# Loading every distance tile by broadcast DMA instead of rebuilding half of them on TensorE, with new gates for loads and slot matmuls

A Trainium2 kernel in raw Bass, reviewed for correctness before it was run.

## The reference

~~~python
import numpy as np
import jax
import jax.numpy as jnp
def _softmax(x, axis=-1):
    return jax.nn.softmax(x, axis=axis)
def _gelu(x):
    return jax.nn.gelu(x, approximate=True)
def _silu(x):
    return jax.nn.silu(x)
def _sigmoid(x):
    return jax.nn.sigmoid(x)
def _layernorm(x, axis=-1, eps=1e-05):
    m = jnp.mean(x, axis=axis, keepdims=True)
    v = jnp.var(x, axis=axis, keepdims=True)
    return (x - m) / jnp.sqrt(v + eps)
def _scatter_add(tgt, idx, src, axis=0):
    return tgt.at[idx].add(src)
def _segment_sum(src, seg, n):
    return jax.ops.segment_sum(src, seg, n)
kernel_name = 'mk_adj_preln_d1_adj_r2_39692c'
def setup_inputs(seed: int=0):
    np.random.seed(seed)
    _w = jnp.asarray
    def _rec_inputs():
        import jax
        import jax.numpy as jnp
        _gk = jax.random.key(seed)
        x = -0.001547 + 1.001 * jax.random.normal(jax.random.fold_in(_gk, 1), (64, 128, 128), jnp.float32)
        _w = (1.0 + jnp.arange(128, dtype=jnp.float32)) ** (-0.5)
        _w = _w / _w.mean()
        _pij = jnp.clip(0.125 * _w[:, None] * _w[None, :], 0.0, 1.0)
        _a = jax.random.uniform(jax.random.fold_in(_gk, 2), (64, 128, 128)) < _pij
        _a = jnp.logical_or(_a, jnp.swapaxes(_a, -1, -2))
        _a = jnp.logical_or(_a, jnp.eye(128, dtype=bool))
        _af = _a.astype(jnp.float32)
        _af = _af * jax.random.uniform(jax.random.fold_in(_gk, 3), (64, 128, 128), jnp.float32, 0.05, 4.99997)
        adj = _af
        return (x, adj)
    x, adj = _rec_inputs()
    def _L0_gnn_setup():
        import jax, jax.numpy as jnp
        import numpy as np
        B, N, NAB, NF, NG = (8, 128, 128, 128, 64)
        CUTOFF = 5.0
        LN2 = float(np.log(2.0))
        def ssp(x):
            return jax.nn.softplus(x) - LN2
        key = jax.random.key(seed)
        ks = jax.random.split(key, 12)
        r = jax.random.normal(ks[0], (B, N, NAB), dtype=jnp.float32)
        e = jax.random.uniform(ks[1], (B, N, N), dtype=jnp.float32) * CUTOFF
        A = (jax.random.uniform(ks[2], (B, N, N)) < 0.3).astype(jnp.float32)
        s = 0.05
        W1 = jax.random.normal(ks[3], (NF, NG), dtype=jnp.float32) * s
        b1 = jnp.zeros((NF,), jnp.float32)
        W2 = jax.random.normal(ks[4], (NF, NF), dtype=jnp.float32) * s
        b2 = jnp.zeros((NF,), jnp.float32)
        Wa = jax.random.normal(ks[5], (NF, NAB), dtype=jnp.float32) * s
        Wd1 = jax.random.normal(ks[6], (NAB, NF), dtype=jnp.float32) * s
        bd1 = jnp.zeros((NAB,), jnp.float32)
        Wd2 = jax.random.normal(ks[7], (NAB, NAB), dtype=jnp.float32) * s
        bd2 = jnp.zeros((NAB,), jnp.float32)
        return {'r': r, 'e': e, 'A': A, 'W1': W1, 'b1': b1, 'W2': W2, 'b2': b2, 'Wa': Wa, 'Wd1': Wd1, 'bd1': bd1, 'Wd2': Wd2, 'bd2': bd2}
    _L0_gnn_all = _L0_gnn_setup()
    _L0_gnn_in = {k: v for k, v in _L0_gnn_all.items() if k in ('W1', 'b1', 'W2', 'b2', 'Wa', 'Wd1', 'bd1', 'Wd2', 'bd2')}
    del _L0_gnn_all
    return {'x': x, 'adj': adj, 'L0_gnn_W1': _L0_gnn_in['W1'], 'L0_gnn_b1': _L0_gnn_in['b1'], 'L0_gnn_W2': _L0_gnn_in['W2'], 'L0_gnn_b2': _L0_gnn_in['b2'], 'L0_gnn_Wa': _L0_gnn_in['Wa'], 'L0_gnn_Wd1': _L0_gnn_in['Wd1'], 'L0_gnn_bd1': _L0_gnn_in['bd1'], 'L0_gnn_Wd2': _L0_gnn_in['Wd2'], 'L0_gnn_bd2': _L0_gnn_in['bd2']}
def reference(x, adj, L0_gnn_W1, L0_gnn_b1, L0_gnn_W2, L0_gnn_b2, L0_gnn_Wa, L0_gnn_Wd1, L0_gnn_bd1, L0_gnn_Wd2, L0_gnn_bd2):
    import jax
    import jax.numpy as jnp
    def _L0_gnn_ref(r, e, A, W1, b1, W2, b2, Wa, Wd1, bd1, Wd2, bd2):
        import jax, jax.numpy as jnp
        import numpy as np
        B, N, NAB, NF, NG = (8, 128, 128, 128, 64)
        CUTOFF = 5.0
        LN2 = float(np.log(2.0))
        def ssp(x):
            return jax.nn.softplus(x) - LN2
        offsets = jnp.linspace(0.0, CUTOFF, NG, dtype=jnp.float32)
        width = offsets[1] - offsets[0]
        coeff = -0.5 / (width * width)
        diff = e[:, :, :, None] - offsets
        g = jnp.exp(coeff * diff * diff)
        h = ssp(jnp.einsum('bijg,fg->bijf', g, W1) + b1)
        Wf = jnp.einsum('bijf,gf->bijg', h, W2) + b2
        rf = jnp.einsum('bjd,fd->bjf', r, Wa)
        Am = A[:, :, :, None]
        Wf = Wf * Am
        y = jnp.einsum('bjf,bijf->bif', rf, Wf * Am)
        y = ssp(jnp.einsum('bif,df->bid', y, Wd1) + bd1)
        y = jnp.einsum('bid,ed->bie', y, Wd2) + bd2
        return y
    h = jnp.maximum(_layernorm(x, axis=-1), 0.0)
    x = x + _L0_gnn_ref(h, adj, adj, L0_gnn_W1, L0_gnn_b1, L0_gnn_W2, L0_gnn_b2, L0_gnn_Wa, L0_gnn_Wd1, L0_gnn_bd1, L0_gnn_Wd2, L0_gnn_bd2)
    return x
_drawn_inputs = setup_inputs
def setup_inputs(seed=0):
    import zlib
    import numpy as np
    out = dict(_drawn_inputs(seed))
    spreads = {'L0_gnn_b1': (0.0, 0.1),
     'L0_gnn_b2': (0.0, 0.1),
     'L0_gnn_bd1': (0.0, 0.346),
     'L0_gnn_bd2': (0.0, 0.1)}
    factors = {}
    for name, (base, spread) in spreads.items():
        noise = np.random.default_rng([zlib.crc32(name.encode()), seed]).standard_normal(out[name].shape)
        drawn = base * np.exp(spread * noise) if base else spread * noise
        out[name] = jnp.asarray(drawn.astype(out[name].dtype))
    for name, factor in factors.items():
        out[name] = (out[name] * factor).astype(out[name].dtype)
    return out
~~~

## The kernel before

This version passed the check below.

~~~python
import numpy as np
import concourse.bass as bass
from concourse import mybir
from contextlib import ExitStack
B, N, F, M = 64, 128, 128, 64
P = 128
ROWS_PER_TILE = 8
TILES = N // ROWS_PER_TILE
GROUPS = 4
ROWS = N // GROUPS
HALF = GROUPS * N
QUARTERS = 4
QT = TILES // QUARTERS
CUTOFF = 5.0
OFFSETS = np.arange(M, dtype=np.float32) * np.float32(CUTOFF / (M - 1))
WIDTH = OFFSETS[1] - OFFSETS[0]
COEFF = float(np.float32(-0.5) / (WIDTH * WIDTH))
LN2 = 0.6931471805599453
EXP_CEILING = 2.0 ** 60
SAFE_Z = 40.0
EPS = 1e-5
SLOT_Y, SLOT_HIDDEN, SLOT_X, SLOT_RF, SLOT_OUT = 2, 4, 10, 12, 14
SLOTS = [SLOT_Y, SLOT_HIDDEN, SLOT_X, SLOT_RF, SLOT_OUT]
STEP_STATS, STEP_NORM = 5, 7
STEP_EXP, STEP_CEILING, STEP_LN, STEP_SOFTPLUS = 5, 7, 9, 11
DIAG_STEP = ROWS + 1
PAIRS = TILES // 4
FIRST_SLOTS = 2
COLUMNS = {"neg_offsets": 1, "b1": 1, "bd1": 1, "w1": M, "w1_t": F, "identity": P, "wa_t": F, "w2_t": F,
           "wd1_t": F, "wd2_t": F, "b2": F, "bd2": F}
def gnn_kernel(nc, x_t, adj_t, dist_rows, weights, selectors, out_t):
    fp32 = mybir.dt.float32
    bf16 = mybir.dt.bfloat16
    fp32r = mybir.dt.float32r
    ALU = mybir.AluOpType
    ACT = mybir.ActivationFunctionType
    AX = mybir.AxisListType.X
    ctx = ExitStack()
    with ctx:
        def sb(name, shape, dt=fp32):
            return ctx.enter_context(nc.sbuf_tensor(name, shape, dt))
        def ps(name, shape):
            return ctx.enter_context(nc.psum_tensor(name, shape, fp32))
        def sem(name):
            return ctx.enter_context(nc.semaphore(name))
        weights_sb = sb("weights_sb", [P, sum(COLUMNS.values())])
        def columns_of(name):
            names = list(COLUMNS)
            first = sum(COLUMNS[other] for other in names[:names.index(name)])
            return weights_sb[:, first:first + COLUMNS[name]]
        offs_col = columns_of("neg_offsets")
        b1_col, bd1_col = columns_of("b1"), columns_of("bd1")
        w1_nat = columns_of("w1")
        w1_sb = columns_of("w1_t")
        ident = columns_of("identity")
        wa_sb, w2_sb = columns_of("wa_t"), columns_of("w2_t")
        wd1_sb, wd2_sb = columns_of("wd1_t"), columns_of("wd2_t")
        b2_all, bd2_all = columns_of("b2"), columns_of("bd2")
        w1_abs = sb("w1_abs", [P, M])
        w1_high = sb("w1_high", [P, F], fp32r)
        w1_low = sb("w1_low", [P, F], fp32r)
        b1_shift = sb("b1_shift", [P, 1])
        half_col = sb("half_col", [P, 1])
        power_col = sb("power_col", [P, 1])
        sel_sb = sb("sel_sb", [3 * ROWS, TILES // 2, P], bf16)
        z_bound = sb("z_bound", [P, 2])
        z_most = sb("z_most", [1, 1])
        z_safe = sb("z_safe", [1, 1], mybir.dt.int32)
        x_sb = sb("x_sb", [P, 2, F])
        adj_sb = sb("adj_sb", [P, 2, N])
        dist_in = sb("dist_in", [ROWS, 2, HALF])
        dist_rest = sb("dist_rest", [ROWS, HALF])
        dist_mid = sb("dist_mid", [ROWS, HALF], bf16)
        dist3 = sb("dist3", [3 * ROWS, 2, HALF], bf16)
        diag = sb("diag", [P, N * DIAG_STEP])
        stats = sb("stats", [P, 6])
        mean_var = sb("mean_var", [P, 2])
        var_eps = sb("var_eps", [P, 1])
        rstd = sb("rstd", [P, 1])
        xn = sb("xn", [P, F])
        xnt = sb("xnt", [P, N])
        rf = sb("rf", [P, 2, F])
        rf_b2 = sb("rf_b2", [P, F])
        x_bd2 = sb("x_bd2", [P, 4, F])
        y_sb = sb("y_sb", [P, F])
        yt = sb("yt", [P, N])
        zd = sb("zd", [P, N])
        soft_d = sb("soft_d", [P, N])
        hd = sb("hd", [P, N])
        out_sb = sb("out_sb", [P, F])
        dist_wide = sb("dist_wide", [P, PAIRS, 2, HALF])
        sq = sb("sq", [P, 2, HALF])
        gauss = sb("gauss", [P, 2, HALF])
        parts = sb("parts", [P, 2, 2, HALF], fp32r)
        soft = sb("soft", [P, 2, 2 * HALF])
        h = sb("h", [P, 2, 2 * HALF])
        msg = sb("msg", [P, 4, 2, HALF])
        z_ps = ps("z_ps", [P, 2, 2 * HALF])
        dist_ps = ps("dist_ps", [P, HALF])
        filt_ps = ps("filt_ps", [P, 2, HALF])
        y_ps = ps("y_ps", [P, HALF])
        slot_ps = dist_ps[:, 0:P]
        first_ps = filt_ps[:, 0, 0:P]
        bound_ps = filt_ps[0:1, 1, 0:P]
        weights_in = sem("weights_in")
        batch_in = sem("batch_in")
        cleared = sem("cleared")
        own_step = sem("own_step")
        bound_ready = sem("bound_ready")
        bound_row = sem("bound_row")
        flag_set = sem("flag_set")
        diag_zeroed = sem("diag_zeroed")
        diag_set = sem("diag_set")
        dist_split = sem("dist_split")
        wide_in = [sem(f"wide_in_{k}") for k in range(PAIRS)]
        dist_ready = sem("dist_ready")
        sq_done = sem("sq_done")
        gauss_done = sem("gauss_done")
        high_done = sem("high_done")
        parts_done = sem("parts_done")
        z_ready = sem("z_ready")
        exp_done = sem("exp_done")
        clamp_done = sem("clamp_done")
        ln_done = sem("ln_done")
        h_done = sem("h_done")
        filt_ready = sem("filt_ready")
        msg_done = sem("msg_done")
        summed = sem("summed")
        y_done = sem("y_done")
        slot_ready = sem("slot_ready")
        slot_done = sem("slot_done")
        mean_done = sem("mean_done")
        var_ready = sem("var_ready")
        rstd_done = sem("rstd_done")
        xn_done = sem("xn_done")
        rf_b2_done = sem("rf_b2_done")
        soft_d_exp = sem("soft_d_exp")
        soft_d_cut = sem("soft_d_cut")
        soft_d_ln = sem("soft_d_ln")
        hd_done = sem("hd_done")
        out_written = sem("out_written")
        FILT_CREDIT, MSG_CREDIT, Y_CREDIT, OUT_CREDIT = 2, 8, 1, 32
        def slot_count(b, slot):
            return FIRST_SLOTS + len(SLOTS) * b + SLOTS.index(slot) + 1
        block = ctx.enter_context(nc.Block())
        LOADS = 16 * 3
        @block.sync
        def _(sp):
            def load(b, buf):
                sp.dma_start(dist_in[:, buf, :], dist_rows[:, b, :]).then_inc(batch_in, 16)
                sp.dma_start(x_sb[:, buf, :], x_t[:, b, :]).then_inc(batch_in, 16)
                sp.dma_start(adj_sb[:, buf, :], adj_t[:, b, :]).then_inc(batch_in, 16)
            def load_wide(k, source):
                for u in range(2):
                    tile_rows = dist_rows[8 * k + u:8 * k + u + 5:4, source, :]
                    sp.dma_start(dist_wide[u * M:(u + 1) * M, k, :, :],
                                 tile_rows.partition_broadcast(M)).then_inc(wide_in[k], 16)
            def batch(b, loads, stores):
                for k in range(PAIRS):
                    sp.wait_ge(sq_done, TILES * b + 4 * k + 3)
                    load_wide(k, b + 1)
                    if k == 0 and loads:
                        sp.wait_ge(dist_split, b + 2)
                        load(b + 2, b % 2)
                if stores:
                    sp.wait_ge(slot_done, slot_count(b, SLOT_OUT))
                    sp.dma_start(out_t[:, b - 1, :], out_sb[:, :]).then_inc(out_written, 16)
            sp.sem_inc(out_written, OUT_CREDIT)
            load(0, 0)
            sp.dma_start(sel_sb[:, :, :], selectors).then_inc(weights_in, 16)
            sp.dma_start(weights_sb[:, :], weights).then_inc(weights_in, 16)
            for k in range(PAIRS):
                load_wide(k, 0)
            sp.wait_ge(batch_in, LOADS)
            load(1, 1)
            batch(0, True, False)
            with sp.Fori(1, B - 2) as b:
                batch(b, True, True)
            batch(B - 2, False, True)
            sp.wait_ge(sq_done, TILES * (B - 1) + 3)
            load_wide(0, B - 1)
            for b, count in ((B - 1, slot_count(B - 1, SLOT_OUT)), (B, slot_count(B, SLOT_HIDDEN) + 1)):
                sp.wait_ge(slot_done, count)
                sp.dma_start(out_t[:, b - 1, :], out_sb[:, :]).then_inc(out_written, 16)
            sp.wait_ge(out_written, OUT_CREDIT + 16 * B)
        WEIGHTS = 16 * 2
        @block.gpsimd
        def _(pool):
            def split(b, buf):
                src = dist_in[:, buf, :]
                nc.gpsimd.tensor_copy(dist3[0:ROWS, buf, :], src)
                pool.drain()
                nc.gpsimd.tensor_tensor(dist_rest[:, :], src, dist3[0:ROWS, buf, :], ALU.subtract)
                pool.drain()
                nc.gpsimd.tensor_copy(dist_mid[:, :], dist_rest[:, :])
                pool.drain()
                nc.gpsimd.tensor_copy(dist3[ROWS:2 * ROWS, buf, :], dist_mid[:, :])
                nc.gpsimd.tensor_tensor(dist3[2 * ROWS:3 * ROWS, buf, :], dist_rest[:, :], dist_mid[:, :],
                                        ALU.subtract)
                pool.drain().then_inc(dist_split, 1)
            def set_diag(b, q):
                r = ROWS // QUARTERS
                to = diag[:, :].rearrange("p (c r s) -> p c r s", c=GROUPS, r=ROWS)[:, :, q * r:(q + 1) * r, 0]
                a = adj_sb[:, b % 2, :].rearrange("p (c r) -> p c r", c=GROUPS)[:, :, q * r:(q + 1) * r]
                nc.gpsimd.tensor_tensor(to, a, a, ALU.mult).then_inc(diag_set, 1)
            def norm_help(b):
                nc.gpsimd.tensor_tensor(x_bd2[:, b % 4, :], x_sb[:, b % 2, :], bd2_all[:, :], ALU.add)
                pool.wait_ge(var_ready, b + 1)
                nc.gpsimd.tensor_tensor(rstd[:, :], var_eps[:, :], power_col[:, :], ALU.pow).then_inc(rstd_done, 1)
            def rf_by_b2(b, count):
                pool.wait_ge(slot_done, count)
                nc.gpsimd.tensor_tensor(rf_b2[:, :], rf[:, b % 2, :], b2_all[:, :], ALU.mult).then_inc(rf_b2_done, 1)
            nc.gpsimd.memset(diag[:, :], 0.0).then_inc(diag_zeroed, 1)
            pool.wait_ge(batch_in, LOADS)
            pool.wait_ge(weights_in, WEIGHTS)
            pool.wait_ge(cleared, 4)
            norm_help(0)
            pool.wait_ge(diag_zeroed, 1)
            for q in range(QUARTERS):
                set_diag(0, q)
            rf_by_b2(0, FIRST_SLOTS)
            with pool.Fori(0, B) as b:
                with pool.If(b < B - 1):
                    pool.wait_ge(batch_in, LOADS * (b + 2))
                    split(b + 1, (b + 1) % 2)
                with pool.Else():
                    pool.sem_inc(dist_split, 1)
                for q in range(QUARTERS):
                    if q == 1:
                        norm_help(b + 1)
                    if q == 3:
                        rf_by_b2(b + 1, slot_count(b, SLOT_RF))
                    pool.wait_ge(summed, MSG_CREDIT + 2 * TILES * b + 2 * QT * (q + 1))
                    set_diag(b + 1, q)
        @block.vector
        def _(dve):
            dve.sem_inc(msg_done, FILT_CREDIT)
            dve.sem_inc(y_done, Y_CREDIT)
            nc.vector.memset(y_sb[:, :], 0.0).then_inc(cleared, 1)
            nc.vector.memset(x_bd2[:, 3, :], 0.0).then_inc(cleared, 1)
            nc.vector.memset(power_col[:, :], -0.5).then_inc(cleared, 1)
            nc.vector.memset(half_col[:, :], 0.5).then_inc(cleared, 1)
            def norm_stats(b):
                nc.vector.bn_stats(stats[:, :], x_sb[:, b % 2, :])
                dve.drain()
                nc.vector.bn_aggr(mean_var[:, :], stats[:, :]).then_inc(mean_done, 1)
                dve.wait_ge(mean_done, b + 1)
                nc.vector.tensor_scalar(var_eps[:, :], mean_var[:, 1:2], EPS, None, ALU.add).then_inc(var_ready, 1)
            def normalise(b):
                dve.wait_ge(rstd_done, b + 1)
                nc.vector.tensor_scalar(xn[:, :], x_sb[:, b % 2, :], mean_var[:, 0:1], rstd[:, 0:1],
                                        ALU.subtract, ALU.mult).then_inc(xn_done, 1)
            def take_x(src, count):
                dve.wait_ge(slot_ready, count)
                nc.vector.tensor_scalar(xnt[:, :], src, 0.0, None, ALU.max).then_inc(slot_done, 1)
            def take_rf(b, src, count):
                dve.wait_ge(slot_ready, count)
                nc.vector.tensor_copy(rf[:, b % 2, :], src).then_inc(slot_done, 1)
            def take_y(count):
                dve.wait_ge(slot_ready, count)
                nc.vector.tensor_copy(yt[:, :], slot_ps).then_inc(slot_done, 1)
            def take_hidden(count):
                dve.wait_ge(slot_ready, count)
                nc.vector.tensor_scalar(zd[:, :], slot_ps, bd1_col[:, 0:1], None, ALU.add).then_inc(slot_done, 1)
            def cut_hidden(turn):
                dve.wait_ge(soft_d_exp, turn)
                nc.vector.tensor_scalar(soft_d[:, :], soft_d[:, :], EXP_CEILING, None, ALU.min).then_inc(soft_d_cut, 1)
            def softplus_hidden(turn):
                dve.wait_ge(soft_d_ln, turn)
                nc.vector.scalar_tensor_tensor(out=hd[:, :], in0=zd[:, :], scalar=-LN2, in1=soft_d[:, :],
                                               op0=ALU.add, op1=ALU.max).then_inc(hd_done, 1)
            def take_out(b, count, written):
                dve.wait_ge(slot_ready, count)
                dve.wait_ge(out_written, written)
                nc.vector.tensor_tensor(out_sb[:, :], slot_ps, x_bd2[:, b % 4, :], ALU.add).then_inc(slot_done, 1)
            def slot(b, n):
                if n == SLOT_Y:
                    take_y(slot_count(b, n))
                if n == SLOT_HIDDEN:
                    take_hidden(slot_count(b, n))
                if n == SLOT_X:
                    take_x(slot_ps, slot_count(b, n))
                if n == SLOT_RF:
                    take_rf(b + 1, slot_ps, slot_count(b, n))
                if n == SLOT_OUT:
                    take_out(b + 3, slot_count(b, n), 16 * b + 16)
            def between(b, n):
                if n == STEP_STATS:
                    dve.wait_ge(dist_split, b + 2)
                    norm_stats(b + 1)
                if n == STEP_NORM:
                    normalise(b + 1)
                if n == STEP_CEILING:
                    cut_hidden(b + 1)
                if n == STEP_SOFTPLUS:
                    softplus_hidden(b + 1)
            def clamp(tile, buf):
                dve.wait_ge(exp_done, tile + 1)
                nc.vector.tensor_scalar(soft[:, buf, :], soft[:, buf, :], EXP_CEILING, None, ALU.min).then_inc(clamp_done, 1)
            def split_high(tile, buf):
                dve.wait_ge(gauss_done, tile + 1)
                for u in range(2):
                    own_half = slice(u * M, (u + 1) * M)
                    nc.vector.tensor_copy(parts[own_half, buf, u, :], gauss[own_half, buf, :]).then_inc(high_done, 1)
            def split_low(tile, buf):
                for u in range(2):
                    own_half, other = slice(u * M, (u + 1) * M), slice((1 - u) * M, (2 - u) * M)
                    dve.wait_ge(high_done, 2 * tile + u + 1)
                    last = nc.vector.tensor_tensor(parts[other, buf, u, :], gauss[own_half, buf, :],
                                                   parts[own_half, buf, u, :].bitcast(fp32), ALU.subtract)
                last.then_inc(parts_done, 1)
            def messages(t, b, n):
                buf = n % 4
                slot(b, n)
                for u in range(2):
                    if u == 1:
                        split_high(t + 3, (n + 1) % 2)
                    dve.wait_ge(filt_ready, 2 * t + u + 1)
                    dve.wait_ge(summed, 2 * t + u + 1)
                    nc.vector.tensor_tensor(msg[:, buf, u, :].rearrange("p (c f) -> p c f", c=GROUPS),
                                            filt_ps[:, u, :].rearrange("p (c f) -> p c f", c=GROUPS),
                                            rf[:, b % 2, None, :].broadcast_to([P, GROUPS, F]),
                                            ALU.mult).then_inc(msg_done, 1)
            def take_sum(b):
                dve.wait_ge(summed, MSG_CREDIT + 2 * TILES * (b + 1))
                nc.vector.tensor_copy(y_sb[:, :], y_ps[:, 0:F]).then_inc(y_done, 1)
            steps = [0]
            def own(instruction):
                steps[0] += 1
                instruction.then_inc(own_step, 1)
                dve.wait_ge(own_step, steps[0])
            dve.wait_ge(batch_in, LOADS)
            src = dist_in[:, 0, :]
            own(nc.vector.tensor_copy(dist3[0:ROWS, 0, :], src))
            own(nc.vector.tensor_tensor(dist_rest[:, :], src, dist3[0:ROWS, 0, :], ALU.subtract))
            own(nc.vector.tensor_copy(dist_mid[:, :], dist_rest[:, :]))
            nc.vector.tensor_copy(dist3[ROWS:2 * ROWS, 0, :], dist_mid[:, :])
            nc.vector.tensor_tensor(dist3[2 * ROWS:3 * ROWS, 0, :], dist_rest[:, :], dist_mid[:, :],
                                    ALU.subtract)
            dve.drain().then_inc(dist_split, 1)
            norm_stats(0)
            dve.wait_ge(weights_in, WEIGHTS)
            own(nc.vector.tensor_copy(w1_high[:, :], w1_sb[:, :]))
            own(nc.vector.tensor_tensor(w1_low[:, :], w1_sb[:, :], w1_high[:, :].bitcast(fp32), ALU.subtract))
            own(nc.vector.scalar_tensor_tensor(out=w1_abs[:, :], in0=w1_nat[:, :], scalar=-1.0, in1=w1_nat[:, :],
                                               op0=ALU.mult, op1=ALU.max))
            own(nc.vector.scalar_tensor_tensor(out=z_bound[:, 1:2], in0=b1_col[:, :], scalar=-1.0, in1=b1_col[:, :],
                                               op0=ALU.mult, op1=ALU.max))
            own(nc.vector.tensor_reduce(z_bound[:, 0:1], w1_abs[:, :], AX, ALU.add))
            nc.vector.tensor_tensor(z_bound[:, 0:1], z_bound[:, 0:1], z_bound[:, 1:2], ALU.add).then_inc(bound_ready, 1)
            own(nc.vector.tensor_scalar(b1_shift[:, :], b1_col[:, :], -LN2, None, ALU.add))
            dve.wait_ge(bound_row, 1)
            own(nc.vector.tensor_reduce(z_most[:, :], bound_ps, AX, ALU.max))
            nc.vector.tensor_scalar(z_safe[:, :], z_most[:, :], SAFE_Z, None, ALU.is_le).then_inc(flag_set, 1)
            split_high(0, 0)
            split_low(0, 0)
            normalise(0)
            split_high(1, 1)
            split_low(1, 1)
            take_x(first_ps, 1)
            take_rf(0, first_ps, 2)
            dve.wait_ge(z_ready, 1)
            split_high(2, 0)
            split_low(2, 0)
            dve.wait_ge(flag_set, 1)
            safe = dve.value_load(z_safe[0:1, 0:1], min_val=0, max_val=1)
            with dve.If(safe > 0):
                with dve.Fori(0, B) as b:
                    for n in range(TILES):
                        t = b * TILES + n
                        messages(t, b, n)
                        split_low(t + 3, (n + 1) % 2)
                        between(b, n)
                    take_sum(b)
            with dve.Else():
                clamp(0, 0)
                with dve.Fori(0, B) as b:
                    for n in range(TILES):
                        t = b * TILES + n
                        buf = n % 2
                        dve.wait_ge(ln_done, t + 1)
                        nc.vector.scalar_tensor_tensor(out=h[:, buf, :], in0=z_ps[:, buf, :], scalar=b1_shift[:, 0:1],
                                                       in1=soft[:, buf, :], op0=ALU.add, op1=ALU.max).then_inc(h_done, 1)
                        clamp(t + 1, 1 - buf)
                        messages(t, b, n)
                        split_low(t + 3, 1 - buf)
                        between(b, n)
                    take_sum(b)
            take_y(slot_count(B, SLOT_Y))
            take_hidden(slot_count(B, SLOT_HIDDEN))
            cut_hidden(B + 1)
            softplus_hidden(B + 1)
            take_out(B - 1, slot_count(B, SLOT_HIDDEN) + 1, 16 * B + 16)
        @block.scalar
        def _(act):
            def square(b, n):
                if n % 2 == 0:
                    k = n % TILES // 4
                    act.wait_ge(wide_in[k], 32 * (b + n // TILES + 1))
                    distances = dist_wide[:, k, n // 2 % 2, :]
                else:
                    act.wait_ge(dist_ready, TILES // 2 * b + (n + 1) // 2)
                    distances = dist_ps[:, :]
                nc.scalar.activation(sq[:, n % 2, :], distances, ACT.Square, bias=offs_col[:, 0:1]).then_inc(sq_done, 1)
            def gaussians(tile, buf):
                act.wait_ge(sq_done, tile + 1)
                nc.scalar.activation(gauss[:, buf, :], sq[:, buf, :], ACT.Exp, scale=COEFF).then_inc(gauss_done, 1)
            def exp_z(tile, buf):
                act.wait_ge(z_ready, tile + 1)
                nc.scalar.activation(soft[:, buf, :], z_ps[:, buf, :], ACT.Exp, bias=b1_col[:, 0:1]).then_inc(exp_done, 1)
            def exp_hidden(count):
                act.wait_ge(slot_done, count)
                nc.scalar.activation(soft_d[:, :], zd[:, :], ACT.Exp).then_inc(soft_d_exp, 1)
            def ln_hidden(turn):
                act.wait_ge(soft_d_cut, turn)
                nc.scalar.activation(soft_d[:, :], soft_d[:, :], ACT.Ln, bias=half_col[:, 0:1],
                                     scale=0.5).then_inc(soft_d_ln, 1)
            def between(b, n):
                if n == STEP_EXP:
                    exp_hidden(slot_count(b, SLOT_HIDDEN))
                if n == STEP_LN:
                    ln_hidden(b + 1)
            nc.scalar.preload_act_table_set("natural_log_exp_and_others")
            act.wait_ge(cleared, 4)
            act.wait_ge(weights_in, WEIGHTS)
            square(0, 0)
            gaussians(0, 0)
            square(0, 1)
            gaussians(1, 1)
            act.wait_ge(parts_done, 1)
            square(0, 2)
            gaussians(2, 0)
            act.wait_ge(flag_set, 1)
            safe = act.value_load(z_safe[0:1, 0:1], min_val=0, max_val=1)
            exp_z(0, 0)
            with act.If(safe > 0):
                with act.Fori(0, B) as b:
                    for n in range(TILES):
                        t = b * TILES + n
                        buf = n % 2
                        act.wait_ge(exp_done, t + 1)
                        nc.scalar.activation(h[:, buf, :], soft[:, buf, :], ACT.Ln, bias=half_col[:, 0:1],
                                             scale=0.5).then_inc(h_done, 1)
                        square(b, n + 3)
                        exp_z(t + 1, 1 - buf)
                        gaussians(t + 3, 1 - buf)
                        between(b, n)
            with act.Else():
                with act.Fori(0, B) as b:
                    for n in range(TILES):
                        t = b * TILES + n
                        buf = n % 2
                        act.wait_ge(clamp_done, t + 1)
                        nc.scalar.activation(soft[:, buf, :], soft[:, buf, :], ACT.Ln, bias=half_col[:, 0:1],
                                             scale=0.5).then_inc(ln_done, 1)
                        square(b, n + 3)
                        exp_z(t + 1, 1 - buf)
                        gaussians(t + 3, 1 - buf)
                        between(b, n)
            exp_hidden(slot_count(B, SLOT_HIDDEN))
            ln_hidden(B + 1)
        @block.tensor
        def _(pe):
            def broadcast(tile, n, parity):
                nc.tensor.matmul(dist_ps[:, :], sel_sb[:, n // 2, :], dist3[:, parity, :], start=True, stop=True).then_inc(dist_ready, 1)
            def filter1(tile, buf):
                pe.wait_ge(parts_done, tile + 1)
                for w, first in ((w1_high, True), (w1_low, False)):
                    for u in range(2):
                        last = nc.tensor.matmul(z_ps[:, buf, u * HALF:(u + 1) * HALF], w[:, :], parts[:, buf, u, :],
                                                start=first, stop=not first)
                last.then_inc(z_ready, 1)
            def filter2(t, b, n, buf):
                pe.wait_ge(h_done, t + 1)
                for u in range(2):
                    if u == 1 and n % 2 == 1:
                        if n - 1 in SLOTS:
                            pe.wait_ge(slot_done, slot_count(b, n - 1))
                        else:
                            pe.wait_ge(sq_done, t + 3)
                        if n + 4 == TILES + 1:
                            pe.wait_ge(dist_split, b + 2)
                        broadcast(t + 4, (n + 4) % TILES, (b + (n + 4) // TILES) % 2)
                    pe.wait_ge(msg_done, 2 * t + u + 1)
                    for c in range(GROUPS):
                        k = u * HALF + c * N
                        last = nc.tensor.matmul(filt_ps[:, u, c * F:(c + 1) * F], h[:, buf, k:k + N], w2_sb[:, :],
                                                start=True, stop=True)
                    last.then_inc(filt_ready, 1)
            def start_sum(b):
                pe.wait_ge(y_done, Y_CREDIT + b)
                pe.wait_ge(rf_b2_done, b + 1)
                pe.wait_ge(diag_set, QUARTERS * (b + 1))
                nc.tensor.matmul(y_ps[:, 0:F], diag[:, 0:N * DIAG_STEP:DIAG_STEP], rf_b2[:, :], start=True, stop=False)
            def add_up(t, n):
                for u in range(2):
                    pe.wait_ge(msg_done, FILT_CREDIT + 2 * t + u + 1)
                    row = 2 * n + u
                    for c in range(GROUPS):
                        columns = c * ROWS * DIAG_STEP + row * ROWS
                        last = nc.tensor.matmul(y_ps[c * ROWS:c * ROWS + row + 1, 0:F],
                                                diag[:, columns:columns + row + 1],
                                                msg[:, n % 4, u, c * F:(c + 1) * F],
                                                start=False, stop=row == ROWS - 1)
                    last.then_inc(summed, 1)
            def transpose_y():
                nc.tensor.transpose(slot_ps, y_sb[:, :], ident[:, :]).then_inc(slot_ready, 1)
            def hidden(count):
                pe.wait_ge(slot_done, count)
                nc.tensor.matmul(slot_ps, wd1_sb[:, :], yt[:, :], start=True, stop=True).then_inc(slot_ready, 1)
            def transpose_x(b, to):
                pe.wait_ge(xn_done, b + 1)
                nc.tensor.transpose(to, xn[:, :], ident[:, :]).then_inc(slot_ready, 1)
            def project(to, count):
                pe.wait_ge(slot_done, count)
                nc.tensor.matmul(to, xnt[:, :], wa_sb[:, :], start=True, stop=True).then_inc(slot_ready, 1)
            def output(turn):
                pe.wait_ge(hd_done, turn)
                nc.tensor.matmul(slot_ps, hd[:, :], wd2_sb[:, :], start=True, stop=True).then_inc(slot_ready, 1)
            def slot(b, n):
                if n == SLOT_Y:
                    pe.wait_ge(y_done, Y_CREDIT + b)
                    transpose_y()
                if n == SLOT_HIDDEN:
                    hidden(slot_count(b, SLOT_Y))
                if n == SLOT_X:
                    transpose_x(b + 1, slot_ps)
                if n == SLOT_RF:
                    project(slot_ps, slot_count(b, SLOT_X))
                if n == SLOT_OUT:
                    output(b + 1)
            pe.sem_inc(summed, MSG_CREDIT)
            pe.wait_ge(cleared, 4)
            pe.wait_ge(weights_in, WEIGHTS)
            pe.wait_ge(dist_split, 1)
            broadcast(1, 1, 0)
            pe.wait_ge(bound_ready, 1)
            nc.tensor.matmul(bound_ps, z_bound[:, 0:1], ident[:, :], start=True, stop=True).then_inc(bound_row, 1)
            filter1(0, 0)
            transpose_x(0, first_ps)
            filter1(1, 1)
            project(first_ps, 1)
            pe.wait_ge(sq_done, 2)
            broadcast(3, 3, 0)
            pe.wait_ge(slot_done, FIRST_SLOTS)
            pe.wait_ge(flag_set, 1)
            with pe.Fori(0, B) as b:
                for n in range(TILES):
                    t = b * TILES + n
                    buf = n % 2
                    if n in SLOTS:
                        pe.wait_ge(sq_done, t + 4)
                        slot(b, n)
                    filter2(t, b, n, buf)
                    filter1(t + 2, buf)
                    if n == 1:
                        start_sum(b)
                    if n % 2 == 1:
                        add_up(t - 1, n - 1)
                        add_up(t, n)
            pe.wait_ge(y_done, Y_CREDIT + B)
            transpose_y()
            hidden(slot_count(B, SLOT_Y))
            pe.wait_ge(slot_done, slot_count(B, SLOT_HIDDEN))
            output(B + 1)
def kernel(x, adj, L0_gnn_W1, L0_gnn_b1, L0_gnn_W2, L0_gnn_b2, L0_gnn_Wa, L0_gnn_Wd1, L0_gnn_bd1, L0_gnn_Wd2, L0_gnn_bd2):
    import ml_dtypes
    import concourse.bacc as bacc
    from concourse.bass_utils import run_bass_kernel_spmd
    rows = adj.reshape(B, GROUPS, ROWS, N).transpose(2, 0, 1, 3).reshape(ROWS, B, HALF)
    sel = np.zeros((3, ROWS, TILES, 2, M), np.float32)
    for r in range(ROWS):
        sel[:, r, r // 2, r % 2, :] = 1.0
    parts = {
        "neg_offsets": np.tile(-OFFSETS, 2).reshape(P, 1), "b1": L0_gnn_b1.reshape(P, 1), "bd1": L0_gnn_bd1.reshape(P, 1),
        "w1": L0_gnn_W1, "w1_t": np.tile(L0_gnn_W1.T, (2, 1)), "identity": np.eye(P, dtype=np.float32),
        "wa_t": L0_gnn_Wa.T, "w2_t": L0_gnn_W2.T, "wd1_t": L0_gnn_Wd1.T, "wd2_t": L0_gnn_Wd2.T,
        "b2": np.tile(L0_gnn_b2, (P, 1)), "bd2": np.tile(L0_gnn_bd2, (P, 1)),
    }
    arrays = {
        "x_t": x.transpose(1, 0, 2), "adj_t": adj.transpose(2, 0, 1), "dist_rows": rows,
        "weights": np.concatenate([parts[name] for name in COLUMNS], axis=1),
        "selectors": sel[:, :, 1::2].reshape(3 * ROWS, TILES // 2, P).astype(ml_dtypes.bfloat16),
    }
    arrays = {k: np.ascontiguousarray(v) for k, v in arrays.items()}
    nc = bacc.Bacc("TRN2", target_bir_lowering=False, num_devices=1)
    args = [nc.dram_tensor(k, v.shape, mybir.dt.from_np(v.dtype), kind="ExternalInput").ap() for k, v in arrays.items()]
    out_t = nc.dram_tensor("out_t", (P, B, F), mybir.dt.float32, kind="ExternalOutput").ap()
    gnn_kernel(nc, *args, out_t)
    got = run_bass_kernel_spmd(nc, [arrays], core_ids=[0]).results[0]["out_t"]
    return np.ascontiguousarray(got.transpose(1, 0, 2))
~~~

## The change

All sixteen distance tiles of a batch now come straight from DRAM by partition-broadcast DMA. The bf16 three-way split, the selector matmuls and the shared distance PSUM bank go away. Tiles are loaded in four quarters, each refilled for the next batch once ScalarE has squared its last tile. The small per-batch matmuls get their own `slot_ps` tensor, gated only by `slot_done`, and the x/adj loads are released by `diag_set` instead of `dist_split`.

~~~diff
--- before.py
+++ after.py
@@ -23,13 +23,12 @@
 SLOTS = [SLOT_Y, SLOT_HIDDEN, SLOT_X, SLOT_RF, SLOT_OUT]
 STEP_STATS, STEP_NORM = 5, 7
 STEP_EXP, STEP_CEILING, STEP_LN, STEP_SOFTPLUS = 5, 7, 9, 11
 DIAG_STEP = ROWS + 1
-PAIRS = TILES // 4
 FIRST_SLOTS = 2
 COLUMNS = {"neg_offsets": 1, "b1": 1, "bd1": 1, "w1": M, "w1_t": F, "identity": P, "wa_t": F, "w2_t": F,
            "wd1_t": F, "wd2_t": F, "b2": F, "bd2": F}
-def gnn_kernel(nc, x_t, adj_t, dist_rows, weights, selectors, out_t):
+def gnn_kernel(nc, x_t, adj_t, dist_rows, weights, out_t):
     fp32 = mybir.dt.float32
     bf16 = mybir.dt.bfloat16
     fp32r = mybir.dt.float32r
     ALU = mybir.AluOpType
@@ -61,18 +60,13 @@
         w1_low = sb("w1_low", [P, F], fp32r)
         b1_shift = sb("b1_shift", [P, 1])
         half_col = sb("half_col", [P, 1])
         power_col = sb("power_col", [P, 1])
-        sel_sb = sb("sel_sb", [3 * ROWS, TILES // 2, P], bf16)
         z_bound = sb("z_bound", [P, 2])
         z_most = sb("z_most", [1, 1])
         z_safe = sb("z_safe", [1, 1], mybir.dt.int32)
         x_sb = sb("x_sb", [P, 2, F])
         adj_sb = sb("adj_sb", [P, 2, N])
-        dist_in = sb("dist_in", [ROWS, 2, HALF])
-        dist_rest = sb("dist_rest", [ROWS, HALF])
-        dist_mid = sb("dist_mid", [ROWS, HALF], bf16)
-        dist3 = sb("dist3", [3 * ROWS, 2, HALF], bf16)
         diag = sb("diag", [P, N * DIAG_STEP])
         stats = sb("stats", [P, 6])
         mean_var = sb("mean_var", [P, 2])
         var_eps = sb("var_eps", [P, 1])
@@ -87,20 +81,19 @@
         zd = sb("zd", [P, N])
         soft_d = sb("soft_d", [P, N])
         hd = sb("hd", [P, N])
         out_sb = sb("out_sb", [P, F])
-        dist_wide = sb("dist_wide", [P, PAIRS, 2, HALF])
+        dist_wide = sb("dist_wide", [P, QUARTERS, QT, HALF])
         sq = sb("sq", [P, 2, HALF])
         gauss = sb("gauss", [P, 2, HALF])
         parts = sb("parts", [P, 2, 2, HALF], fp32r)
         soft = sb("soft", [P, 2, 2 * HALF])
         h = sb("h", [P, 2, 2 * HALF])
         msg = sb("msg", [P, 4, 2, HALF])
         z_ps = ps("z_ps", [P, 2, 2 * HALF])
-        dist_ps = ps("dist_ps", [P, HALF])
+        slot_ps = ps("slot_ps", [P, P])
         filt_ps = ps("filt_ps", [P, 2, HALF])
         y_ps = ps("y_ps", [P, HALF])
-        slot_ps = dist_ps[:, 0:P]
         first_ps = filt_ps[:, 0, 0:P]
         bound_ps = filt_ps[0:1, 1, 0:P]
         weights_in = sem("weights_in")
         batch_in = sem("batch_in")
@@ -110,11 +103,9 @@
         bound_row = sem("bound_row")
         flag_set = sem("flag_set")
         diag_zeroed = sem("diag_zeroed")
         diag_set = sem("diag_set")
-        dist_split = sem("dist_split")
-        wide_in = [sem(f"wide_in_{k}") for k in range(PAIRS)]
-        dist_ready = sem("dist_ready")
+        wide_in = [sem(f"wide_in_{k}") for k in range(QUARTERS)]
         sq_done = sem("sq_done")
         gauss_done = sem("gauss_done")
         high_done = sem("high_done")
         parts_done = sem("parts_done")
@@ -142,63 +133,50 @@
         FILT_CREDIT, MSG_CREDIT, Y_CREDIT, OUT_CREDIT = 2, 8, 1, 32
         def slot_count(b, slot):
             return FIRST_SLOTS + len(SLOTS) * b + SLOTS.index(slot) + 1
         block = ctx.enter_context(nc.Block())
-        LOADS = 16 * 3
+        LOADS = 16 * 2
         @block.sync
         def _(sp):
             def load(b, buf):
-                sp.dma_start(dist_in[:, buf, :], dist_rows[:, b, :]).then_inc(batch_in, 16)
                 sp.dma_start(x_sb[:, buf, :], x_t[:, b, :]).then_inc(batch_in, 16)
                 sp.dma_start(adj_sb[:, buf, :], adj_t[:, b, :]).then_inc(batch_in, 16)
             def load_wide(k, source):
                 for u in range(2):
-                    tile_rows = dist_rows[8 * k + u:8 * k + u + 5:4, source, :]
+                    rows = dist_rows[2 * QT * k + u:2 * QT * (k + 1):2, source, :]
                     sp.dma_start(dist_wide[u * M:(u + 1) * M, k, :, :],
-                                 tile_rows.partition_broadcast(M)).then_inc(wide_in[k], 16)
-            def batch(b, loads, stores):
-                for k in range(PAIRS):
-                    sp.wait_ge(sq_done, TILES * b + 4 * k + 3)
+                                 rows.partition_broadcast(M)).then_inc(wide_in[k], 16)
+            def batch(b, following, stores):
+                for k in range(QUARTERS):
+                    sp.wait_ge(sq_done, TILES * b + QT * (k + 1))
                     load_wide(k, b + 1)
-                    if k == 0 and loads:
-                        sp.wait_ge(dist_split, b + 2)
-                        load(b + 2, b % 2)
+                    if k == 1:
+                        sp.wait_ge(diag_set, QUARTERS * (b + 1) + 1)
+                        load(following, b % 2)
                 if stores:
                     sp.wait_ge(slot_done, slot_count(b, SLOT_OUT))
                     sp.dma_start(out_t[:, b - 1, :], out_sb[:, :]).then_inc(out_written, 16)
             sp.sem_inc(out_written, OUT_CREDIT)
+            load_wide(0, 0)
             load(0, 0)
-            sp.dma_start(sel_sb[:, :, :], selectors).then_inc(weights_in, 16)
             sp.dma_start(weights_sb[:, :], weights).then_inc(weights_in, 16)
-            for k in range(PAIRS):
+            for k in range(1, QUARTERS):
                 load_wide(k, 0)
             sp.wait_ge(batch_in, LOADS)
             load(1, 1)
-            batch(0, True, False)
+            batch(0, 2, False)
             with sp.Fori(1, B - 2) as b:
-                batch(b, True, True)
-            batch(B - 2, False, True)
-            sp.wait_ge(sq_done, TILES * (B - 1) + 3)
+                batch(b, b + 2, True)
+            batch(B - 2, B - 1, True)
+            sp.wait_ge(sq_done, TILES * (B - 1) + QT)
             load_wide(0, B - 1)
             for b, count in ((B - 1, slot_count(B - 1, SLOT_OUT)), (B, slot_count(B, SLOT_HIDDEN) + 1)):
                 sp.wait_ge(slot_done, count)
                 sp.dma_start(out_t[:, b - 1, :], out_sb[:, :]).then_inc(out_written, 16)
             sp.wait_ge(out_written, OUT_CREDIT + 16 * B)
-        WEIGHTS = 16 * 2
+        WEIGHTS = 16
         @block.gpsimd
         def _(pool):
-            def split(b, buf):
-                src = dist_in[:, buf, :]
-                nc.gpsimd.tensor_copy(dist3[0:ROWS, buf, :], src)
-                pool.drain()
-                nc.gpsimd.tensor_tensor(dist_rest[:, :], src, dist3[0:ROWS, buf, :], ALU.subtract)
-                pool.drain()
-                nc.gpsimd.tensor_copy(dist_mid[:, :], dist_rest[:, :])
-                pool.drain()
-                nc.gpsimd.tensor_copy(dist3[ROWS:2 * ROWS, buf, :], dist_mid[:, :])
-                nc.gpsimd.tensor_tensor(dist3[2 * ROWS:3 * ROWS, buf, :], dist_rest[:, :], dist_mid[:, :],
-                                        ALU.subtract)
-                pool.drain().then_inc(dist_split, 1)
             def set_diag(b, q):
                 r = ROWS // QUARTERS
                 to = diag[:, :].rearrange("p (c r s) -> p c r s", c=GROUPS, r=ROWS)[:, :, q * r:(q + 1) * r, 0]
                 a = adj_sb[:, b % 2, :].rearrange("p (c r) -> p c r", c=GROUPS)[:, :, q * r:(q + 1) * r]
@@ -219,13 +197,9 @@
             for q in range(QUARTERS):
                 set_diag(0, q)
             rf_by_b2(0, FIRST_SLOTS)
             with pool.Fori(0, B) as b:
-                with pool.If(b < B - 1):
-                    pool.wait_ge(batch_in, LOADS * (b + 2))
-                    split(b + 1, (b + 1) % 2)
-                with pool.Else():
-                    pool.sem_inc(dist_split, 1)
+                pool.wait_ge(batch_in, LOADS * (b + 2))
                 for q in range(QUARTERS):
                     if q == 1:
                         norm_help(b + 1)
                     if q == 3:
@@ -257,12 +231,12 @@
                 dve.wait_ge(slot_ready, count)
                 nc.vector.tensor_copy(rf[:, b % 2, :], src).then_inc(slot_done, 1)
             def take_y(count):
                 dve.wait_ge(slot_ready, count)
-                nc.vector.tensor_copy(yt[:, :], slot_ps).then_inc(slot_done, 1)
+                nc.vector.tensor_copy(yt[:, :], slot_ps[:, :]).then_inc(slot_done, 1)
             def take_hidden(count):
                 dve.wait_ge(slot_ready, count)
-                nc.vector.tensor_scalar(zd[:, :], slot_ps, bd1_col[:, 0:1], None, ALU.add).then_inc(slot_done, 1)
+                nc.vector.tensor_scalar(zd[:, :], slot_ps[:, :], bd1_col[:, 0:1], None, ALU.add).then_inc(slot_done, 1)
             def cut_hidden(turn):
                 dve.wait_ge(soft_d_exp, turn)
                 nc.vector.tensor_scalar(soft_d[:, :], soft_d[:, :], EXP_CEILING, None, ALU.min).then_inc(soft_d_cut, 1)
             def softplus_hidden(turn):
@@ -271,23 +245,23 @@
                                                op0=ALU.add, op1=ALU.max).then_inc(hd_done, 1)
             def take_out(b, count, written):
                 dve.wait_ge(slot_ready, count)
                 dve.wait_ge(out_written, written)
-                nc.vector.tensor_tensor(out_sb[:, :], slot_ps, x_bd2[:, b % 4, :], ALU.add).then_inc(slot_done, 1)
+                nc.vector.tensor_tensor(out_sb[:, :], slot_ps[:, :], x_bd2[:, b % 4, :], ALU.add).then_inc(slot_done, 1)
             def slot(b, n):
                 if n == SLOT_Y:
                     take_y(slot_count(b, n))
                 if n == SLOT_HIDDEN:
                     take_hidden(slot_count(b, n))
                 if n == SLOT_X:
-                    take_x(slot_ps, slot_count(b, n))
+                    take_x(slot_ps[:, :], slot_count(b, n))
                 if n == SLOT_RF:
-                    take_rf(b + 1, slot_ps, slot_count(b, n))
+                    take_rf(b + 1, slot_ps[:, :], slot_count(b, n))
                 if n == SLOT_OUT:
                     take_out(b + 3, slot_count(b, n), 16 * b + 16)
             def between(b, n):
                 if n == STEP_STATS:
-                    dve.wait_ge(dist_split, b + 2)
+                    dve.wait_ge(batch_in, LOADS * (b + 2))
                     norm_stats(b + 1)
                 if n == STEP_NORM:
                     normalise(b + 1)
                 if n == STEP_CEILING:
@@ -329,16 +303,8 @@
                 steps[0] += 1
                 instruction.then_inc(own_step, 1)
                 dve.wait_ge(own_step, steps[0])
             dve.wait_ge(batch_in, LOADS)
-            src = dist_in[:, 0, :]
-            own(nc.vector.tensor_copy(dist3[0:ROWS, 0, :], src))
-            own(nc.vector.tensor_tensor(dist_rest[:, :], src, dist3[0:ROWS, 0, :], ALU.subtract))
-            own(nc.vector.tensor_copy(dist_mid[:, :], dist_rest[:, :]))
-            nc.vector.tensor_copy(dist3[ROWS:2 * ROWS, 0, :], dist_mid[:, :])
-            nc.vector.tensor_tensor(dist3[2 * ROWS:3 * ROWS, 0, :], dist_rest[:, :], dist_mid[:, :],
-                                    ALU.subtract)
-            dve.drain().then_inc(dist_split, 1)
             norm_stats(0)
             dve.wait_ge(weights_in, WEIGHTS)
             own(nc.vector.tensor_copy(w1_high[:, :], w1_sb[:, :]))
             own(nc.vector.tensor_tensor(w1_low[:, :], w1_sb[:, :], w1_high[:, :].bitcast(fp32), ALU.subtract))
@@ -393,16 +359,12 @@
             take_out(B - 1, slot_count(B, SLOT_HIDDEN) + 1, 16 * B + 16)
         @block.scalar
         def _(act):
             def square(b, n):
-                if n % 2 == 0:
-                    k = n % TILES // 4
-                    act.wait_ge(wide_in[k], 32 * (b + n // TILES + 1))
-                    distances = dist_wide[:, k, n // 2 % 2, :]
-                else:
-                    act.wait_ge(dist_ready, TILES // 2 * b + (n + 1) // 2)
-                    distances = dist_ps[:, :]
-                nc.scalar.activation(sq[:, n % 2, :], distances, ACT.Square, bias=offs_col[:, 0:1]).then_inc(sq_done, 1)
+                k = n % TILES // QT
+                act.wait_ge(wide_in[k], 32 * (b + n // TILES + 1))
+                nc.scalar.activation(sq[:, n % 2, :], dist_wide[:, k, n % QT, :], ACT.Square,
+                                     bias=offs_col[:, 0:1]).then_inc(sq_done, 1)
             def gaussians(tile, buf):
                 act.wait_ge(sq_done, tile + 1)
                 nc.scalar.activation(gauss[:, buf, :], sq[:, buf, :], ACT.Exp, scale=COEFF).then_inc(gauss_done, 1)
             def exp_z(tile, buf):
@@ -460,28 +422,18 @@
             exp_hidden(slot_count(B, SLOT_HIDDEN))
             ln_hidden(B + 1)
         @block.tensor
         def _(pe):
-            def broadcast(tile, n, parity):
-                nc.tensor.matmul(dist_ps[:, :], sel_sb[:, n // 2, :], dist3[:, parity, :], start=True, stop=True).then_inc(dist_ready, 1)
             def filter1(tile, buf):
                 pe.wait_ge(parts_done, tile + 1)
                 for w, first in ((w1_high, True), (w1_low, False)):
                     for u in range(2):
                         last = nc.tensor.matmul(z_ps[:, buf, u * HALF:(u + 1) * HALF], w[:, :], parts[:, buf, u, :],
                                                 start=first, stop=not first)
                 last.then_inc(z_ready, 1)
-            def filter2(t, b, n, buf):
+            def filter2(t, buf):
                 pe.wait_ge(h_done, t + 1)
                 for u in range(2):
-                    if u == 1 and n % 2 == 1:
-                        if n - 1 in SLOTS:
-                            pe.wait_ge(slot_done, slot_count(b, n - 1))
-                        else:
-                            pe.wait_ge(sq_done, t + 3)
-                        if n + 4 == TILES + 1:
-                            pe.wait_ge(dist_split, b + 2)
-                        broadcast(t + 4, (n + 4) % TILES, (b + (n + 4) // TILES) % 2)
                     pe.wait_ge(msg_done, 2 * t + u + 1)
                     for c in range(GROUPS):
                         k = u * HALF + c * N
                         last = nc.tensor.matmul(filt_ps[:, u, c * F:(c + 1) * F], h[:, buf, k:k + N], w2_sb[:, :],
@@ -503,75 +455,67 @@
                                                 msg[:, n % 4, u, c * F:(c + 1) * F],
                                                 start=False, stop=row == ROWS - 1)
                     last.then_inc(summed, 1)
             def transpose_y():
-                nc.tensor.transpose(slot_ps, y_sb[:, :], ident[:, :]).then_inc(slot_ready, 1)
-            def hidden(count):
-                pe.wait_ge(slot_done, count)
-                nc.tensor.matmul(slot_ps, wd1_sb[:, :], yt[:, :], start=True, stop=True).then_inc(slot_ready, 1)
+                nc.tensor.transpose(slot_ps[:, :], y_sb[:, :], ident[:, :]).then_inc(slot_ready, 1)
+            def hidden():
+                nc.tensor.matmul(slot_ps[:, :], wd1_sb[:, :], yt[:, :], start=True, stop=True).then_inc(slot_ready, 1)
             def transpose_x(b, to):
                 pe.wait_ge(xn_done, b + 1)
                 nc.tensor.transpose(to, xn[:, :], ident[:, :]).then_inc(slot_ready, 1)
-            def project(to, count):
-                pe.wait_ge(slot_done, count)
+            def project(to):
                 nc.tensor.matmul(to, xnt[:, :], wa_sb[:, :], start=True, stop=True).then_inc(slot_ready, 1)
             def output(turn):
                 pe.wait_ge(hd_done, turn)
-                nc.tensor.matmul(slot_ps, hd[:, :], wd2_sb[:, :], start=True, stop=True).then_inc(slot_ready, 1)
+                nc.tensor.matmul(slot_ps[:, :], hd[:, :], wd2_sb[:, :], start=True, stop=True).then_inc(slot_ready, 1)
             def slot(b, n):
+                if n in SLOTS:
+                    pe.wait_ge(slot_done, slot_count(b, n) - 1)
                 if n == SLOT_Y:
                     pe.wait_ge(y_done, Y_CREDIT + b)
                     transpose_y()
                 if n == SLOT_HIDDEN:
-                    hidden(slot_count(b, SLOT_Y))
+                    hidden()
                 if n == SLOT_X:
-                    transpose_x(b + 1, slot_ps)
+                    transpose_x(b + 1, slot_ps[:, :])
                 if n == SLOT_RF:
-                    project(slot_ps, slot_count(b, SLOT_X))
+                    project(slot_ps[:, :])
                 if n == SLOT_OUT:
                     output(b + 1)
             pe.sem_inc(summed, MSG_CREDIT)
             pe.wait_ge(cleared, 4)
             pe.wait_ge(weights_in, WEIGHTS)
-            pe.wait_ge(dist_split, 1)
-            broadcast(1, 1, 0)
             pe.wait_ge(bound_ready, 1)
             nc.tensor.matmul(bound_ps, z_bound[:, 0:1], ident[:, :], start=True, stop=True).then_inc(bound_row, 1)
             filter1(0, 0)
             transpose_x(0, first_ps)
             filter1(1, 1)
-            project(first_ps, 1)
-            pe.wait_ge(sq_done, 2)
-            broadcast(3, 3, 0)
+            pe.wait_ge(slot_done, 1)
+            project(first_ps)
             pe.wait_ge(slot_done, FIRST_SLOTS)
             pe.wait_ge(flag_set, 1)
             with pe.Fori(0, B) as b:
                 for n in range(TILES):
                     t = b * TILES + n
                     buf = n % 2
-                    if n in SLOTS:
-                        pe.wait_ge(sq_done, t + 4)
-                        slot(b, n)
-                    filter2(t, b, n, buf)
+                    slot(b, n)
+                    filter2(t, buf)
                     filter1(t + 2, buf)
                     if n == 1:
                         start_sum(b)
                     if n % 2 == 1:
                         add_up(t - 1, n - 1)
                         add_up(t, n)
             pe.wait_ge(y_done, Y_CREDIT + B)
             transpose_y()
-            hidden(slot_count(B, SLOT_Y))
+            pe.wait_ge(slot_done, slot_count(B, SLOT_Y))
+            hidden()
             pe.wait_ge(slot_done, slot_count(B, SLOT_HIDDEN))
             output(B + 1)
 def kernel(x, adj, L0_gnn_W1, L0_gnn_b1, L0_gnn_W2, L0_gnn_b2, L0_gnn_Wa, L0_gnn_Wd1, L0_gnn_bd1, L0_gnn_Wd2, L0_gnn_bd2):
-    import ml_dtypes
     import concourse.bacc as bacc
     from concourse.bass_utils import run_bass_kernel_spmd
     rows = adj.reshape(B, GROUPS, ROWS, N).transpose(2, 0, 1, 3).reshape(ROWS, B, HALF)
-    sel = np.zeros((3, ROWS, TILES, 2, M), np.float32)
-    for r in range(ROWS):
-        sel[:, r, r // 2, r % 2, :] = 1.0
     parts = {
         "neg_offsets": np.tile(-OFFSETS, 2).reshape(P, 1), "b1": L0_gnn_b1.reshape(P, 1), "bd1": L0_gnn_bd1.reshape(P, 1),
         "w1": L0_gnn_W1, "w1_t": np.tile(L0_gnn_W1.T, (2, 1)), "identity": np.eye(P, dtype=np.float32),
         "wa_t": L0_gnn_Wa.T, "w2_t": L0_gnn_W2.T, "wd1_t": L0_gnn_Wd1.T, "wd2_t": L0_gnn_Wd2.T,
@@ -579,9 +523,8 @@
     }
     arrays = {
         "x_t": x.transpose(1, 0, 2), "adj_t": adj.transpose(2, 0, 1), "dist_rows": rows,
         "weights": np.concatenate([parts[name] for name in COLUMNS], axis=1),
-        "selectors": sel[:, :, 1::2].reshape(3 * ROWS, TILES // 2, P).astype(ml_dtypes.bfloat16),
     }
     arrays = {k: np.ascontiguousarray(v) for k, v in arrays.items()}
     nc = bacc.Bacc("TRN2", target_bir_lowering=False, num_devices=1)
     args = [nc.dram_tensor(k, v.shape, mybir.dt.from_np(v.dtype), kind="ExternalInput").ap() for k, v in arrays.items()]
~~~

## The check

The check is the build for the chip, then a run in the instruction-level simulator with its race detector on. The run must end, and the outputs must be finite and agree with the reference within bounds. The ways it can end:

A. it passes
B. a data race: two accesses to the same memory (SBUF, PSUM or DRAM) that nothing orders, a PSUM bank conflict among them
C. a semaphore race: a wait that different increments can meet, or an increment or clear that is not ordered with a wait and can change what the wait sees
D. deadlock or hang: instructions wait on each other for ever, whether the build finds the cycle, the simulator stops, or the run times out
E. NaN or inf turns up in an output or on the way
F. wrong values: finite, but they differ from the reference by more than the check allows
G. a read of memory that was never written or still holds another tile's data, or an access out of bounds
H. the build refuses the kernel: no space, an operand or instruction that the hardware rules do not allow, or a check of the builder such as low-precision accumulation
I. the chip stops the program with an error

## The review, before the run

**PSUM layout (least trusted).** `dist_ps` filled a whole bank of 512 fp32; `slot_ps = ps("slot_ps", [P, P])` asks for only 512 bytes and sits between `z_ps` (4 banks) and `filt_ps`.

- If the allocator rounds to banks, the layout is 4+1+2+1 = 8 banks and every tensor stays aligned.
- If it packs bytes, `filt_ps` starts 512 bytes into a bank. VectorE reading `filt_ps[:, 0]` would then share a bank with TensorE writing `filt_ps[:, 1]`. The last quarter of `filt_ps[:, 1]` would also share a bank with `y_ps[:, 0:F]`, where `start=True` clears accumulation bits.

No line of the kernel settles this. Whole-bank allocation is the likelier behaviour.

**`dist_wide`.** `dist_rows[2 * QT * k + u:2 * QT * (k + 1):2, source, :]` gives rows 8k+u, +2, +4, +6. That is four rows for either u, with a maximum of 31. Tile n = 4k+j reads `[:, k, n % QT, :]`, which holds row 2n+u on half u: correct. Shapes are [64, 4, 512] on both sides.
- Refill: `sp.wait_ge(sq_done, TILES * b + QT * (k + 1))` covers the last square of quarter k, tile 16b+4k+3. The write cannot pass a read.
- `wide_in[k]` gains 32 per load. The final squares n = 16..18 need 32·65 on `wide_in[0]`. Loads are 1 + 63 + 1 = 65: met.

**`batch_in`.** Two DMAs make 32 per load. Loads are 0, 1, 2, then 3..63, then the extra `batch(B - 2, B - 1, True)`: 65 in all. The largest wait, `LOADS * (b + 2)` at b = 63, needs 65. Load b+2 is issued only after `diag_set` 4(b+1)+1. That means `set_diag(b+1, 0)` ran, and Pool had already waited for load b+1. Later increments cannot stand in for missing ones.

**Reuse of `x_sb` and `adj_sb`.** Load b+2 overwrites buffer b%2. All four `set_diag(b, q)` are counted. `set_diag(b+1, 0)` also waits for tile 3 of batch b to be summed. That follows VectorE's messages, hence `norm_stats(b)` and `normalise(b)` of the batch before.

The `x_bd2` add on Pool has no increment of its own, and the drains in `split` are gone. Its read of `x_sb` and write of `x_bd2` now rest on later Pool completions (`rstd_done`, `diag_set`). Each Q7 core is FIFO and an instruction completes only when all cores do, so this holds. The old code leaned on the same in-order rule for VectorE in `split_low`, where only the last of two instructions increments.

**Slots.** `pe.wait_ge(slot_done, slot_count(b, n) - 1)` means every earlier slot has been taken. It covers reuse of `slot_ps` and readiness of `yt` and `xnt`. `output` still waits on `hd_done`, `transpose_x` on `xn_done`. In the epilogue, `transpose_y` waits on `y_done`, which VectorE raises after the last `take_out`; the next two waits are explicit.

**Removed waits.** The `sq_done` waits on TensorE protected only `dist_ps`. `z_ps`, `h`, `parts` and `gauss` are still ordered by `h_done`, `z_ready` and `parts_done`.

**Deadlock.** SP pauses in batch b until tile 3 is summed. By then all four quarters of batch b were issued during batch b-1, so ScalarE does not depend on the paused instruction. Pool's wait for load b+1 refers to SP's previous batch. In the prologue, TensorE waits for `bound_ready`, which VectorE reaches after `weights_in`; 16 matches the one remaining weights DMA.

**Space, reads, numerics.** `dist_wide` grows to 32 KiB per partition and the total is about 112 KiB. The trailing dummy batch reads reloaded data. Odd tiles now use exact fp32 distances, the same path the even tiles already used.

Chances: A 0.76, B 0.13, C 0.02, D 0.03, E 0.01, F 0.02, G 0.01, H 0.02, I 0.00.

Forecast: A.

## The result

The version passed the check.

## Why

The change passes because each wait it removes had either protected something that no longer exists, or has a replacement that counts out exactly. The slips below are worked from the code; all are not run.

**`dist_wide` refill.** ScalarE raises `sq_done` once per tile, so a count of 16b+4k+4 means tile 16b+4k+3 is squared. `sp.wait_ge(sq_done, TILES * b + QT * (k + 1))` waits for exactly that, the last tile of quarter k. The old `4 * k + 3` stopped at tile 4k+2, because only even tiles then came from `dist_wide`. Kept here, it would let the DMA overwrite tile 4k+3 while ScalarE may still read it.

**Arrival of quarters.** In trip 63 the squares with n = 16, 17, 18 need 32·65 on `wide_in[0]`. The loads are one before the batches, one in each of batches 0 to 62, and the closing `load_wide(0, B - 1)`: 65. Without that last one, ScalarE would wait for ever.

**`batch_in`.** Pool and VectorE both wait for `LOADS * (b + 2)`. At b = 63 that is 32·65 = 2080. Loads 0 to 63 give 2048, and the repeated load in `batch(B - 2, B - 1, True)` gives the rest. Dropping it would hang both engines. `WEIGHTS = 16` had to follow the removal of the `selectors` DMA; left at 32, the prologue would hang.

**One pair in flight.** The Trainium skill's page "DMA: Bandwidth & Descriptors" warns that two DMAs in flight on one semaphore can satisfy a wait early. Load b+2 goes out only after `diag_set` 4(b+1)+1, and Pool had waited for load b+1 before that increment. In the prologue `sp.wait_ge(batch_in, LOADS)` stands before `load(1, 1)`. So successive load pairs never overlap.

**Reuse of `x_sb` and `adj_sb`.** That same increment comes from `set_diag(b + 1, 0)`, which waits for `summed` 8+32b+8, tiles 0 to 3 of batch b. All four `set_diag(b, q)` precede it on Pool. The messages behind those sums follow `normalise(b)` on VectorE.

**No circle through SP.** The `diag_set` wait stands after the refills of quarters 0 and 1. All distances of batch b and load b+1 were issued in the batch before, so the first four tiles of batch b need nothing from behind the pause.

**Slots.** `pe.wait_ge(slot_done, slot_count(b, n) - 1)` demands that every earlier slot be taken. It orders reuse of `slot_ps` and makes `yt` and `xnt` ready. The dropped `sq_done` waits guarded only ScalarE's reads of `dist_ps`.

**PSUM.** `slot_ps` asks for 512 bytes between `z_ps` and `filt_ps`. Packed by bytes, the last quarter of `filt_ps[:, 1]` would share a bank with `y_ps[:, 0:F]`. The `start=True` matmuls into that quarter would then clear written-bits of `y_ps` during the running sum, and VectorE reads of one half of `filt_ps` could meet TensorE writes to the other. A correct, race-free run speaks for whole-bank placement, but the allocator's rule is not shown.

The run also does not show which ordering rule the detector credits for the `x_bd2` add, which has no increment of its own.

## On a chip

The pass does not show the Pool ordering on silicon: with the drains of `split` gone, the `x_bd2` add is covered only by later Pool increments. The Trainium skill's "GPSIMD Engine Reference" supports this, since each core takes its instructions in order and completion needs all eight cores, but the page does not say outright that a later completion covers an earlier instruction's accesses, and no chip run is shown. Nothing shown tells whether the change is faster.

## The review in hindsight

The forecast was right. What decided it was the counting: 65 loads against the largest waits on `batch_in` and `wide_in[0]`, and `diag_set` 4(b+1)+1 traced back through `summed` to the earlier readers of `x_sb`. The deadlock paragraph also asked what SP had issued before it paused, which closes that circle.

The review named `slot_ps` as least trusted and said honestly "No line of the kernel settles this." That holds: every earlier PSUM tensor filled whole banks, so the earlier pass could not show how a small one is placed. It named both consequences of packing, a bank conflict and cleared accumulation bits.

One step was thin. "Later increments cannot stand in for missing ones" rests on at most one load pair being in flight. The preceding sentences supply this for the loop, but the prologue's `sp.wait_ge(batch_in, LOADS)` before `load(1, 1)` was not quoted.

## What to carry to other kernels

When an intermediate buffer is removed, list each wait that guarded it and ask what else that wait was ordering; here `dist_split` also released the next loads and `norm_stats`. Recount every semaphore at the last trip, where a dummy batch may need one more increment than there are real batches. When several DMAs share a semaphore, show for each wait that no DMA beyond those it counts can start before those have landed. When a PSUM tensor shrinks below a bank, work out which banks its neighbours would touch under either placement.
